# A change to a kernel

A Trainium2 kernel in Tile for eight cores. Each change is traced through the code before it is run; then its result is given, and at the end why.

## The inputs

From the reference program:

~~~python
kernel_name = 'mk_decoder_postln_d1_seqx_r8_390068'
~~~

The reference program's inputs, by name, type and shape, before any split over the cores:

~~~text
x: bfloat16 [4, 256, 128]
ctx_1024: bfloat16 [4, 256, 128]
L0_attn_qkv_w: bfloat16 [384, 128]
L0_attn_temperature: bfloat16 [16, 1, 1]
L0_attn_proj_w: bfloat16 [128, 128]
L0_attn_proj_b: bfloat16 [128]
L0_xattn_Wq: bfloat16 [128, 128]
L0_xattn_bq: bfloat16 [128]
L0_xattn_Wk: bfloat16 [128, 128]
L0_xattn_bk: bfloat16 [128]
L0_xattn_Wv: bfloat16 [128, 128]
L0_xattn_bv: bfloat16 [128]
L0_xattn_Er: bfloat16 [256, 8]
L0_ffn_router_w: bfloat16 [128, 8]
L0_ffn_router_b: bfloat16 [8]
L0_ffn_w1: bfloat16 [8, 128, 1024]
L0_ffn_b1: bfloat16 [8, 1024]
L0_ffn_w2: bfloat16 [8, 512, 128]
L0_ffn_b2: bfloat16 [8, 128]
~~~

## The kernel

This version passes the check below.

~~~python
import ml_dtypes
import numpy as np
import concourse.bass as bass
import concourse.tile as tile
from concourse import bass_isa, mybir
BF = mybir.dt.bfloat16
F32 = mybir.dt.float32
ALU = mybir.AluOpType
ACTF = mybir.ActivationFunctionType
from concourse.libnrt import CoreAddress, logical_to_physical_core_id
from concourse.replica_groups import get_dma_mask_from_physical
NEG = -1.0e30
TEMP_MIN = 1.0 / (8.0 * 75.0)
CROSS_LIM = 140.0
REL_SHARE = 2.6875
def input_shard_spec():
    return {
        "x": (("core_a", "core_b"), None, None),
        "ctx_1024": (("core_a", "core_b"), None, None),
    }
def _consts():
    p = np.arange(128)
    m4 = ((p[:, None] % 32) // 8 == np.arange(4)[None, :]) * 1.0
    m8 = ((p[:, None] % 64) // 8 == np.arange(8)[None, :]) * 1.0
    dm = (p[:, None] % 8 == 7 - np.arange(64)[None, :] // 8) * 1.0
    sel = (p[None, :] % 8 == 7 - p[:, None]) * 1.0
    wneg = np.where(p[:, None] <= np.arange(128)[None, :], 0.0, NEG)
    hind = (p[:, None] // 8 == np.arange(16)[None, :]) * 1.0
    bd = (p[:, None] // 8 == p[None, :] // 8) * 1.0
    rept = (p[:, None] == p[None, :] % 8) * 1.0
    eye = (p[:, None] == np.arange(64)[None, :] // 8) * 1.0
    return np.concatenate([m4, m8, dm, wneg, hind, bd, rept, sel, eye, REL_SHARE * hind], axis=1).astype(ml_dtypes.bfloat16)
def kernel(tc, ins, outs):
    nc = tc.nc
    ins = {k: v[tuple(slice(None) for _ in v.shape)] for k, v in ins.items()}
    out = outs[0][:, :, :]
    V, S, G, PE = nc.vector, nc.scalar, nc.gpsimd, nc.tensor
    ca_d = nc.inline_tensor(_consts(), name="const_a")
    zero_d = nc.inline_tensor(np.zeros((1, 1088), dtype=ml_dtypes.bfloat16), name="const_z")
    x, ctx = ins["x"], ins["ctx_1024"]
    half = nc.vector.partition_id() % 2
    half_g = nc.gpsimd.partition_id() % 2
    pid = nc.partition_id()
    totals = set()
    I32 = mybir.dt.int32
    ENG = [mybir.EngineType.DVE]
    with (
        tc.sbuf_pool(name="sb", bufs=1) as sb,
        tc.tile_pool(name="drp", bufs=1, space=bass.MemoryType.DRAM) as drp,
        tc.psum_pool(name="ps2", bufs=2) as ps2,
        tc.psum_pool(name="psa", bufs=1) as psa,
        tc.psum_pool(name="psb", bufs=1) as psb,
        tc.psum_pool(name="ps1", bufs=2) as ps1,
    ):
        cnt = [0]
        def T(shape, dt=BF, name=None):
            cnt[0] += 1
            return sb.tile(shape, dt, name=name or f"t{cnt[0]}")
        def PT(pool, shape, dt, tag):
            cnt[0] += 1
            return pool.tile(shape, dt, name=f"{tag}_{cnt[0]}", tag=tag)
        def P2(shape, dt=F32):
            return PT(ps2, shape, dt, "p2")
        def P1(shape, dt=F32):
            return PT(ps1, shape, dt, "p1")
        def PB(shape, dt=F32):
            return PT(psb, shape, dt, "pb")
        def PA(shape, dt=F32):
            return PT(psa, shape, dt, "pa")
        xin = T([128, 2, 128], name="xin")
        wqkv = T([128, 3, 128], name="wqkv")
        ca = T([128, 684], name="ca")
        temp = T([128, 16], name="temp")
        tempc = T([128, 1], F32, name="tempc")
        th16 = T([128, 16], F32, name="th16")
        w4 = T([128, 4, 128], name="w4")
        cin = T([128, 2, 128], name="cin")
        er8 = T([128, 3, 2, 64], name="er8")
        erp = drp.tile([1, 3136], BF, name="erp")
        rows = T([128, 4, 128], name="rows")
        bq8 = T([8, 128], name="bq8")
        rw = T([128, 8], name="rw")
        rbb = T([128, 8], name="rbb")
        b1 = T([128, 1024], name="b1")
        b2 = T([128, 128], name="b2")
        w1 = T([128, 8, 1024], name="w1")
        w2 = T([128, 8, 4, 128], name="w2")
        ident = T([128, 128], name="ident")
        epst = T([128, 1], F32, name="epst")
        eps4 = T([128, 1], F32, name="eps4")
        ident2 = T([128, 128], name="ident2")
        seen = T([128, 1], name="seen")
        junk = T([128, 3, 128], name="junk")
        junks = T([128, 4], F32, name="junks")
        onesb = T([128, 256], name="onesb")
        onesm = T([128, 128], name="onesm")
        v9 = T([128, 2, 16, 9], name="v9")
        v9x = T([128, 2, 16, 9], name="v9x")
        ert = T([128, 384], name="ert")
        didx = T([128, 2, 128, 2], name="didx")
        pidx = T([128, 1], F32, name="pidx")
        pt = T([128, 2, 16, 128], name="pt")
        ptx = T([128, 2, 16, 128], name="ptx")
        ohT = T([128, 128], name="ohT")
        identf = T([128, 128], F32, name="identf")
        ms = tc.manual_schedule(
            engines={
                mybir.EngineType.DVE,
                mybir.EngineType.Pool,
                mybir.EngineType.PE,
                mybir.EngineType.Activation,
                mybir.EngineType.SP,
            }
        )
        ms.__enter__()
        warm_p = P2([128, 2, 512])
        def warm(n, tile=None, w=128):
            for _ in range(n):
                PE.matmul(
                    (tile if tile is not None else warm_p[:, 0, 0:w]),
                    lhsT=onesb[:, 0:128],
                    rhs=onesb[:, 0:w],
                    start=True,
                    stop=True,
                    skip_group_check=True,
                )
        V.memset(onesb[:], 1.0)
        sp = nc.sync.dma_start
        gp_dma = nc.gpsimd.dma_start
        sp(out=xin[:], in_=x[0].rearrange("(t p) c -> p t c", p=128))
        wq3 = ins["L0_attn_qkv_w"].rearrange("(t p) c -> p t c", p=128)
        nc.scalar.dma_start(out=wqkv[:, 0, :], in_=wq3[:, 0, :])
        sp(out=wqkv[:, 1:3, :], in_=wq3[:, 1:3, :])
        S.preload_act_table_set("natural_log_exp_and_others")
        nc.scalar.dma_start(out=ca[:], in_=ca_d[:, :])
        t_in = ins["L0_attn_temperature"].flatten()
        sp(out=temp[:], in_=t_in.partition_broadcast(128))
        W4 = ("L0_xattn_Wk", "L0_xattn_Wv", "L0_xattn_Wq", "L0_attn_proj_w")
        nc.scalar.dma_start(out=cin[:], in_=ctx[0].rearrange("(t p) c -> p t c", p=128))
        sp(out=w4[:, 0, :], in_=ins[W4[0]])
        sp(out=w4[:, 2, :], in_=ins[W4[2]])
        sp(out=w4[:, 3, :], in_=ins[W4[3]])
        sp(out=w4[:, 1, :], in_=ins[W4[1]])
        G.memset(ident[:], 0.0)
        G.affine_select(
            out=ident[:],
            in_=ident[:],
            compare_op=ALU.not_equal,
            fill=1.0,
            base=0,
            pattern=[[-1, 128]],
            channel_multiplier=1,
        )
        ident = ident[:]
        V.memset(rows[:], 0.0)
        gp_dma(out=erp[:, 0:2048], in_=ins["L0_xattn_Er"].rearrange("r d -> (r d)").unsqueeze(0))
        gp_dma(out=erp[:, 2048:3136], in_=zero_d[:, :])
        BIAS = ("L0_attn_proj_b", "L0_xattn_bq", "L0_xattn_bk", "L0_xattn_bv")
        for i in (2, 1):
            gp_dma(out=rows[0:1, i, :], in_=ins[BIAS[i]].unsqueeze(0))
        for i in (0, 3):
            sp(out=rows[0:1, i, :], in_=ins[BIAS[i]].unsqueeze(0))
        er_ap = erp[:, :]
        for g in range(2):
            sp(out=er8[:, :, g, :], in_=bass.AP(er_ap.tensor, er_ap.offset, [[8, 128], [1024, 3], [1, 64]]))
        sp(out=bq8[:], in_=ins[BIAS[1]].partition_broadcast(8))
        m4, m8, dm, wneg = ca[:, 0:4], ca[:, 4:12], ca[:, 12:76], ca[:, 76:204]
        hind, bd, rept, sel = ca[:, 204:220], ca[:, 220:348], ca[0:8, 348:476], ca[0:8, 476:604]
        eye, hind_r = ca[0:8, 604:668], ca[:, 668:684]
        V.memset(b1[:], 0.0)
        V.memset(b2[:], 0.0)
        V.memset(v9[:], 1.0)
        V.memset(v9x[:], 1.0)
        warm(14)
        G.memset(epst[:], 1.0e-5)
        G.memset(eps4[:], 4.0e-5)
        G.memset(onesm[:], 1.0 / 128.0)
        G.iota(pidx[:], pattern=[[0, 1]], base=0, channel_multiplier=1, allow_small_or_imprecise_dtypes=True)
        sp(out=rw[:], in_=ins["L0_ffn_router_w"])
        sp(out=rbb[:], in_=ins["L0_ffn_router_b"].partition_broadcast(128))
        sp(out=b1[0:8, :], in_=ins["L0_ffn_b1"])
        sp(out=b2[0:8, :], in_=ins["L0_ffn_b2"])
        for q in range(4):
            e = slice(2 * q, 2 * q + 2)
            sp(out=w1[:, e, :], in_=ins["L0_ffn_w1"][e].rearrange("e c f -> c e f"))
        for e in range(8):
            sp(out=w2[:, e], in_=ins["L0_ffn_w2"][e].rearrange("(k f) d -> f k d", f=128))
        b_proj, b_q, b_k, b_v = (rows[:, i, :] for i in range(4))
        xT = T([128, 2, 128], name="xT")
        xo = T([128, 128], name="xo")
        wTq = T([128, 128], name="wTq")
        wTkv = T([128, 2, 128], name="wTkv")
        tinvc = T([128, 1], F32, name="tinvc")
        tmx = T([128, 1], F32, name="tmx")
        flag_s = T([128, 1], I32, name="flag_s")
        n2q = T([128, 1], F32, name="n2q")
        rq = T([128, 2], F32, name="rq")
        n2 = T([128, 2], F32, name="n2")
        lnn = T([128, 2], F32, name="lnn")
        rn = T([128, 2], F32, name="rn")
        kT = T([128, 256], name="kT")
        ktb = [T([128, 256], name=f"ktb{h}") for h in range(4)]
        qT = T([128, 128], name="qT")
        qu = T([128, 128], name="qu")
        dgq = T([128, 128], name="dgq")
        m4f = T([128, 4], F32, name="m4f")
        cT = T([128, 2, 128], name="cT")
        w4T = T([128, 4, 128], name="w4T")
        xT_p = P1([128, 2, 128], BF)
        for i in range(2):
            PE.transpose(xT_p[:, i, :], xin[:, i, :], ident)
        xTf = xT_p[:].rearrange("p a b -> p (a b)")
        V.tensor_copy(xo[:, 0:64], xTf[:, bass.ds(half * 64, 64)])
        V.tensor_copy(xo[:, 64:128], xTf[:, bass.ds(192 - half * 64, 64)])
        V.tensor_copy(xT[:], xT_p[:])
        wT_p = PA([128, 128], BF)
        PE.transpose(wT_p[:], wqkv[:, 0, :], ident)
        S.copy(wTq[:], wT_p[:])
        warm(2)
        wT2_p = P1([128, 2, 128], BF)
        for i in range(2):
            PE.transpose(wT2_p[:, i, :], wqkv[:, 1 + i, :], ident)
        V.tensor_copy(wTkv[:], wT2_p[:])
        q_p = PB([128, 128])
        PE.matmul(q_p[:], lhsT=xo[:], rhs=wTq[:], start=True, stop=True)
        S.activation(junk[:, 2, :], q_p[:], ACTF.Square, accum_out=n2q[:])
        S.copy(qu[:], q_p[:])
        V.tensor_reduce(tmx[:], temp[:], mybir.AxisListType.X, ALU.min, apply_absolute_value=True)
        V.tensor_scalar(n2q[:], n2q[:], 1.0e-24, None, ALU.max)
        V.scalar_tensor_tensor(th16[:], temp[:], 1.0, hind, ALU.mult, ALU.mult, accum_out=tempc[:])
        V.tensor_scalar(flag_s[:], tmx[:], TEMP_MIN, None, ALU.is_lt)
        V.reciprocal(tinvc[:], tempc[:])
        warm(4)
        kT_p = P1([128, 256])
        PE.matmul(kT_p[:], lhsT=wTkv[:, 0, :], rhs=xT[:], start=True, stop=True)
        kn_p = PA([128, 2, 128])
        for i in range(2):
            PE.matmul(kn_p[:, i], lhsT=xT[:, i, :], rhs=wTkv[:, 0, :], start=i == 0, stop=True, skip_group_check=True)
        v_p = P1([128, 2, 128])
        for i in range(2):
            PE.matmul(v_p[:, i], lhsT=xT[:, i, :], rhs=wTkv[:, 1, :], start=i == 0, stop=True, skip_group_check=True)
        warm(4)
        G.tensor_scalar(m4f[:], m4, tinvc[:], 2.0**17, ALU.mult, ALU.mult)
        S.activation(rq[:, 1:2], n2q[:], ACTF.Ln, scale=float(2.0**20))
        S.activation(rq[:, 0:1], rq[:, 1:2], ACTF.Exp, scale=-0.5)
        V.tensor_copy(kT[:], kT_p[:])
        for i in range(2):
            S.activation(junk[:, i, :], kn_p[:, i, :], ACTF.Square, accum_out=n2[:, i : i + 1])
        V.tensor_scalar(dgq[:], ident, rq[:, 0:1], None, ALU.mult)
        qT_p = PB([128, 128])
        PE.matmul(qT_p[:], lhsT=qu[:], rhs=dgq[:], start=True, stop=True)
        S.copy(qT[:], qT_p[:])
        for h in range(4):
            V.tensor_scalar(ktb[h][:], kT[:], m4f[:, h : h + 1], None, ALU.mult)
        G.tensor_scalar(n2[:], n2[:], 1.0e-24, None, ALU.max)
        S.activation(lnn[:], n2[:], ACTF.Ln, scale=float(2.0**20))
        S.activation(rn[:], lnn[:], ACTF.Exp, scale=-0.5)
        fs = nc.values_load(flag_s[0:1, 0:1], engines=ENG, min_val=0, max_val=1)
        w4T_p = P1([128, 4, 128], BF)
        cT_p = P1([128, 2, 128], BF)
        def partition_max(dst, src):
            n = src.shape[1]
            t = T([128, n], F32)
            V.transpose(t[:], src)
            r = T([128, n // 32], F32)
            V.tensor_reduce(r[:], t[:].rearrange("p (b i) -> p b i", i=32), mybir.AxisListType.X, ALU.max)
            m = T([32, n // 32], F32)
            V.tensor_copy(m[:], r[0:32])
            for a in range(1, 4):
                c = T([32, n // 32], F32)
                V.tensor_copy(c[:], r[32 * a : 32 * a + 32])
                V.tensor_tensor(m[:], m[:], c[:], ALU.max)
            V.tensor_copy(
                t[0:32].rearrange("p (b i) -> p b i", i=32), m[:].unsqueeze(2).broadcast_to([32, n // 32, 32])
            )
            V.transpose(dst[0:32], t[0:32])
            for a in range(1, 4):
                V.tensor_copy(dst[32 * a : 32 * a + 32], dst[0:32])
        st = {}
        def scores(gp, kt):
            s = P2([128, 2, 4, 128])
            for h in range(4):
                for gi in range(2):
                    r = slice(64 * gp + 32 * gi, 64 * gp + 32 * gi + 32)
                    PE.matmul(
                        s[:, gi, h],
                        lhsT=ktb[h][r, 128 * kt : 128 * kt + 128],
                        rhs=qT[r],
                        start=h == 0,
                        stop=True,
                        skip_group_check=True,
                    )
            st[gp, kt] = s[:].rearrange("p a h b -> p (a h b)")
        def true_max(gp):
            t = [st[gp, kt] for kt in range(2)]
            with tc.If(fs == 1):
                t0 = T([128, 1024], F32)
                mx = T([128, 1024], F32)
                ri = T([128, 2], F32)
                V.tensor_scalar(t0[:], t[0], rn[:, 0:1], None, ALU.mult)
                V.scalar_tensor_tensor(t0[:], t[1], rn[:, 1:2], t0[:], ALU.mult, ALU.max)
                partition_max(mx[:], t0[:])
                V.reciprocal(ri[:], rn[:, 0:2])
                for kt in range(2):
                    V.scalar_tensor_tensor(t0[:], t[kt], rn[:, kt : kt + 1], mx[:], ALU.mult, ALU.subtract)
                    V.tensor_scalar(t[kt], t0[:], ri[:, kt : kt + 1], None, ALU.mult)
        def exps(gp, kt):
            S.activation(
                pt[:, kt, 8 * gp : 8 * gp + 8, :].rearrange("p h i -> p (h i)"),
                st[gp, kt],
                ACTF.Exp,
                scale=rn[:, kt : kt + 1],
            )
        av = PA([128, 16, 9])
        def avs(gp, kt):
            for h in range(8 * gp, 8 * gp + 8):
                PE.matmul(
                    av[:, h, :],
                    lhsT=pt[:, kt, h, :],
                    rhs=v9[:, kt, h, :],
                    start=(gp, kt) == (0, 0) and h == 0,
                    stop=(gp, kt) == (1, 1) and h == 15,
                    skip_group_check=True,
                )
        ke = T([128, 2, 256], name="ke")
        exs = T([128, 3, 184], name="exs")
        kbd = T([128, 8, 256], name="kbd")
        wqc = T([128, 128], name="wqc")
        wpc = T([128, 128], name="wpc")
        xb = T([128, 128], name="xb")
        mk = T([128, 2, 64], name="mk")
        gbd = T([128, 128], name="gbd")
        prod = T([128, 512], name="prod")
        hm = T([128, 1], F32, name="hm")
        hok = T([128, 1], name="hok")
        flag_x = T([1, 1], I32, name="flag_x")
        rwc = T([128, 8], F32, name="rwc")
        def expand(eng, dst, src, mask):
            n = src.shape[0]
            for g in range(2):
                a = src[:, 64 * g : 64 * g + 64].rearrange("p (h d) -> p h d", h=8)
                eng.tensor_tensor(
                    dst[:, :, g],
                    a.unsqueeze(2).broadcast_to([n, 8, 8, 8]),
                    mask.rearrange("p (b d) -> p b d", b=8).unsqueeze(1).broadcast_to([n, 8, 8, 8]),
                    ALU.mult,
                )
        warm(4)
        scores(0, 0)
        scores(0, 1)
        for i in (0, 2, 3, 1):
            PE.transpose(w4T_p[:, i, :], w4[:, i, :], ident)
        for i in range(2):
            PE.transpose(cT_p[:, i, :], cin[:, i, :], ident)
        true_max(0)
        exps(0, 0)
        exps(0, 1)
        for i in range(2):
            V.tensor_copy(v9[:, i, :, 0:8], v_p[:, i, :].rearrange("p (h d) -> p h d", h=16))
        V.tensor_copy(w4T[:], w4T_p[:])
        V.tensor_copy(cT[:], cT_p[:])
        G.tensor_copy(mk[:, 0, :], wneg[:, bass.ds(half_g * 64, 64)])
        G.tensor_copy(mk[:, 1, :], wneg[:, bass.ds(64 - half_g * 64, 64)])
        bqx = T([8, 8, 2, 8, 8], name="bqx")
        expand(G, bqx, bq8[:], eye)
        warm(8, av[:].rearrange("p a b -> p (a b)")[:, 0:128])
        g_p = P1([128, 2, 128])
        PE.matmul(g_p[:, 1], lhsT=onesm[:], rhs=w4T[:, 2, :], start=True, stop=True)
        PE.matmul(g_p[:, 0], lhsT=b_q, rhs=b_q, start=True, stop=False)
        PE.matmul(g_p[:, 0], lhsT=w4T[:, 2, :], rhs=w4T[:, 2, :], start=False, stop=True)
        V.scalar_tensor_tensor(wqc[:], g_p[:, 1], -1.0, w4T[:, 2, :], ALU.mult, ALU.add)
        erT_p = PB([128, 3, 128], BF)
        for i in range(3):
            PE.transpose(erT_p[:, i, :], er8[:, i].rearrange("p g f -> p (g f)"), ident)
        scores(1, 0)
        kx_p = P1([128, 256])
        PE.matmul(kx_p[:], lhsT=b_k, rhs=onesb[:], start=True, stop=False)
        PE.matmul(kx_p[:], lhsT=w4T[:, 0, :], rhs=cT[:], start=False, stop=True)
        V.tensor_copy(ert[:], erT_p[:].rearrange("p a b -> p (a b)"))
        wp_p = PB([128, 129])
        warm(4, wp_p[:, 0:128])
        PE.matmul(wp_p[:, 0:128], lhsT=w4[:, 3, :], rhs=wqc[:], start=True, stop=True, skip_group_check=True)
        PE.matmul(wp_p[:, 128:129], lhsT=b_proj, rhs=onesb[:, 0:1], start=False, stop=True, skip_group_check=True)
        scores(1, 1)
        true_max(1)
        exps(1, 0)
        exps(1, 1)
        bpc = T([128, 1], F32, name="bpc")
        V.tensor_tensor(gbd[:], g_p[:, 0], bd, ALU.mult)
        V.tensor_copy(ke[:, 0, :], kx_p[:])
        V.tensor_copy(wpc[:], wp_p[:, 0:128])
        V.tensor_copy(bpc[:], wp_p[:, 128:129])
        G.tensor_tensor(
            kbd[:],
            ke[:, 0, :].unsqueeze(1).broadcast_to([128, 8, 256]),
            m8.unsqueeze(2).broadcast_to([128, 8, 256]),
            ALU.mult,
        )
        for i, o in enumerate((192 - half_g * 64, half_g * 64, half_g * 64 + 128)):
            G.tensor_copy(exs[:, i, :], ert[:, bass.ds(o, 184)])
        G.memset(ptx[:, 1, :, 0:64], 0.0)
        G.tensor_copy(identf[:], ident)
        G.tensor_scalar(ident2[:], ident, 2.0, None, ALU.mult)
        G.tensor_scalar(b2[:], b2[:], 2.0, None, ALU.mult)
        for e in range(4):
            G.tensor_scalar(didx[:, e // 2, :, e % 2], ident, float(e - 255), 255.0, ALU.mult, ALU.add)
        kr_p = P1([128, 256])
        PE.matmul(kr_p[:], lhsT=rept, rhs=ert[0:8, 0:256], start=True, stop=True)
        V.tensor_copy(ke[:, 1, :], kr_p[:])
        V.tensor_scalar(xb[:], xo[:], bpc[:], None, ALU.add)
        avs(0, 0)
        def mask(bank, i):
            PE.matmul(
                bank,
                lhsT=ident,
                rhs=mk[:, i, :].unsqueeze(2).broadcast_to([128, 64, 8]),
                start=True,
                stop=False,
                skip_group_check=True,
            )
        gk_p = P1([128, 512])
        warm(6, gk_p[:, 0:128])
        PE.matmul(gk_p[:], lhsT=gbd[:], rhs=ke[:], start=True, stop=True)
        V.tensor_tensor(prod[:], gk_p[:], ke[:].rearrange("p a b -> p (a b)"), ALU.mult)
        y1 = PB([128, 128])[:]
        PE.matmul(y1, lhsT=onesb[:, 0:128], rhs=b_proj, start=True, stop=False, skip_group_check=True)
        PE.matmul(y1, lhsT=xo[:], rhs=ident, start=False, stop=False, skip_group_check=True)
        avs(0, 1)
        avs(1, 0)
        qe00 = P2([128, 257])
        qe_p = {(0, 0): qe00[:, 0:256].rearrange("p (h i) -> p h i", h=4)}
        ok_p = qe00[0:1, 256:257]
        warm(3, qe00[:, 0:128])
        qe_p[0, 1] = P2([128, 4, 64])[:]
        def spread_bias(q, u):
            for hh in range(4):
                PE.matmul(
                    qe_p[q, u][:, hh, :],
                    lhsT=bqx[:, 4 * u + hh].rearrange("p g b d -> p (g b d)"),
                    rhs=sel[:, 0:64],
                    start=hh == 0,
                    stop=False,
                    skip_group_check=True,
                )
        avs(1, 1)
        vxt = P1([128, 320])
        vx_p, hk_p = vxt[:, 0:256].rearrange("p (k c) -> p k c", k=2), vxt[:, 256:320]
        for kt in range(2):
            PE.matmul(
                vx_p[:, kt, :], lhsT=onesb[:, 0:128], rhs=b_v, start=kt == 0, stop=False, skip_group_check=True
            )
            PE.matmul(
                vx_p[:, kt, :], lhsT=cT[:, kt, :], rhs=w4T[:, 1, :], start=False, stop=True, skip_group_check=True
            )
        for c in range(4):
            PE.matmul(
                hk_p[:, 16 * c : 16 * c + 16],
                lhsT=prod[:, 128 * c : 128 * c + 128],
                rhs=hind if c < 2 else hind_r,
                start=False,
                stop=True,
                skip_group_check=True,
            )
        for kt in range(2):
            S.copy(v9x[:, kt, :, 0:8], vx_p[:, kt, :].rearrange("p (h d) -> p h d", h=16))
        qn_p = P1([128, 128])
        PE.matmul(qn_p[:], lhsT=xb[:], rhs=wqc[:], start=True, stop=False)
        spread_bias(0, 0)
        spread_bias(0, 1)
        qb = T([128, 4, 64], name="qb")
        S.copy(qb[:], qe_p[0, 0])
        rl = T([128, 16], F32, name="rl")
        V.reciprocal(rl[:], av[:, :, 8])
        o1 = T([128, 16, 8], name="o1")
        V.tensor_tensor(o1[:], av[:, :, 0:8], rl[:].unsqueeze(2).broadcast_to([128, 16, 8]), ALU.mult)
        oT_p = PA([128, 128], BF)
        PE.transpose(oT_p[:], o1[:].rearrange("p h d -> p (h d)"), ident)
        oT = T([128, 128], name="oT")
        V.tensor_copy(oT[:], oT_p[:])
        V.tensor_reduce(hm[:], hk_p, mybir.AxisListType.X, ALU.max)
        V.tensor_scalar(hok[:], hm[:], CROSS_LIM, None, ALU.is_le)
        PE.matmul(y1, lhsT=oT[:], rhs=w4T[:, 3, :], start=False, stop=True, skip_group_check=True)
        PE.matmul(qn_p[:], lhsT=oT[:], rhs=wpc[:], start=False, stop=True)
        sxl = [P1([128, 64, 8])]
        PE.matmul(ok_p, lhsT=hok[:], rhs=onesb[:, 0:1], start=False, stop=True, skip_group_check=True)
        for _ in range(2):
            mask(sxl[0][:], 0)
        sxl.append(P1([128, 64, 8]))
        def ln_stats(src, bs=None, eps=epst):
            if bs is None:
                bs = T([128, 6], F32)
                V.bn_stats(bs[:], src)
            mv = T([128, 2], F32)
            V.bn_aggr(mv[:], bs[:])
            rs = T([128, 2], F32)
            S.activation(rs[:, 1:2], mv[:, 1:2], ACTF.Ln, bias=eps[:])
            S.activation(rs[:, 0:1], rs[:, 1:2], ACTF.Exp, scale=-0.5)
            return mv[:, 0:1], rs[:, 0:1]
        qnx = T([128, 128], name="qnx")
        S.copy(qnx[:], qn_p[:])
        bs1 = T([128, 6], F32, name="bs1")
        V.bn_stats(bs1[:], y1)
        y1s = T([128, 128], F32, name="y1s")
        S.copy(y1s[:], y1)
        mu1, rs1 = ln_stats(None, bs1[:])
        mask(sxl[1][:], 0)
        qne = T([128, 8, 2, 8, 8], name="qne")
        expand(V, qne, qnx[:], dm)
        qe_p[1, 1] = PB([128, 4, 64])[:]
        spread_bias(1, 1)
        qx_p = PA([128, 128])
        PE.matmul(qx_p[:], lhsT=b_q, rhs=onesb[:, 0:128], start=True, stop=False)
        dg = T([128, 128], name="dg")
        V.tensor_scalar(dg[:], ident, rs1, None, ALU.mult)
        V.tensor_scalar(flag_x[:], ok_p, 127.5, None, ALU.is_lt)
        fx = nc.values_load(flag_x[0:1, 0:1], engines=ENG, min_val=0, max_val=1)
        x1f = T([128, 128], F32, name="x1f")
        qxT = T([128, 128], name="qxT")
        qe = [T([128, 2, 8, 8, 4], name=f"qe{q}") for q in range(2)]
        def qk(bank, g, hh, kt, hi, first):
            r = slice(64 * g, 64 * g + 64)
            PE.matmul(
                bank[:, :, hh],
                lhsT=kbd[r, hh, 128 * kt : 128 * kt + 128],
                rhs=qxT[r, 64 * hi : 64 * hi + 64],
                start=first,
                stop=False,
                skip_group_check=True,
            )
        def rel(bank, g, seg, a, hi):
            r = slice(64 * g, 64 * g + 64)
            PE.matmul(
                bank[:, 8 * a : 8 * a + 8, :],
                lhsT=exs[r, seg, 56 - 8 * a : 56 - 8 * a + 128],
                rhs=qe[hi][r, :, a].rearrange("p u b h -> p b u h"),
                start=False,
                stop=a == 7,
                skip_group_check=True,
            )
        def slow_reduce(parts):
            t0 = T([128, 512], F32)
            mx = T([128, 512], F32)
            parts = [p.rearrange("p a b -> p (a b)") for p in parts]
            V.tensor_copy(t0[:], parts[0])
            for p in parts[1:]:
                V.tensor_tensor(t0[:], p, t0[:], ALU.max)
            partition_max(mx[:], t0[:])
            for p in parts:
                V.tensor_tensor(p, p, mx[:], ALU.subtract)
        def spread(q, u):
            for hh in range(4):
                PE.matmul(
                    qe_p[q, u][:, hh, :],
                    lhsT=qne[:, 4 * u + hh].rearrange("p g b d -> p (g b d)"),
                    rhs=dg[:, 64 * q : 64 * q + 64],
                    start=(q, u) == (1, 0) and hh == 0,
                    stop=True,
                    skip_group_check=True,
                )
        def take(q, u):
            dst = qe[q][:, u].rearrange("p a b h -> p h (a b)")
            if u:
                S.copy(dst, qe_p[q, u])
            elif q:
                V.tensor_tensor(dst, qe_p[q, u], qb[:], ALU.add)
            else:
                V.tensor_copy(dst, qe_p[q, u])
        isq8 = 1.0 / float(np.sqrt(8.0))
        PE.matmul(qx_p[:], lhsT=qnx[:], rhs=dg[:], start=False, stop=True)
        S.copy(qxT[:], qx_p[:])
        for u in range(2):
            spread(0, u)
            take(0, u)
        spread(1, 1)
        take(1, 1)
        qe_p[1, 0] = PA([128, 4, 64])[:]
        spread(1, 0)
        take(1, 0)
        for hh in range(8):
            for g in range(2):
                qk(sxl[g], g, hh, 0, 0, False)
        for a in range(8):
            for g in range(2):
                rel(sxl[g], g, 0, a, 0)
        with tc.If(fx == 1):
            for g in range(2):
                slow_reduce([sxl[g][:]])
        V.tensor_scalar(x1f[:], y1s[:], mu1, rs1, ALU.subtract, ALU.mult)
        for g in range(2):
            S.activation(
                ptx[:, 0, 8 * g : 8 * g + 8, 0:64].rearrange("p h i -> p i h"), sxl[g][:], ACTF.Exp, scale=isq8
            )
        sxh = P2([128, 2, 64, 8])
        for hh in range(8):
            for g in range(2):
                qk(sxh[:, g], g, hh, 0, 1, hh == 0)
        for a in range(8):
            for g in range(2):
                rel(sxh[:, g], g, 1, a, 1)
        sxk = P2([128, 2, 64, 8])
        for g in range(2):
            mask(sxk[:, g], 1)
        for hh in range(8):
            for g in range(2):
                qk(sxk[:, g], g, hh, 1, 1, False)
        for a in range(8):
            for g in range(2):
                rel(sxk[:, g], g, 2, a, 1)
        with tc.If(fx == 1):
            for g in range(2):
                slow_reduce([sxh[:, g], sxk[:, g]])
        rm_p = PA([128, 8])
        PE.matmul(rm_p[:], lhsT=onesm[:], rhs=rw[:], start=True, stop=True)
        V.scalar_tensor_tensor(rwc[:], rm_p[:], -1.0, rw[:], ALU.mult, ALU.add)
        V.tensor_copy(seen[:], didx[:, 1, 0:1, 1])
        x1T_p = PB([128, 128])
        PE.transpose(x1T_p[:], x1f[:], identf[:])
        x1T = T([128, 128], F32, name="x1T")
        V.tensor_copy(x1T[:], x1T_p[:])
        S.activation(
            ptx[:, 0, :, 64:128].rearrange("p (g h) i -> p g i h", g=2), sxh[:], ACTF.Exp, scale=isq8
        )
        for g in range(2):
            S.activation(
                ptx[:, 1, 8 * g : 8 * g + 8, 64:128].rearrange("p h i -> p i h"), sxk[:, g], ACTF.Exp, scale=isq8
            )
        wt = P2([128, 2, 512])
        def spare(n):
            for g in range(n):
                mask(wt[:, g % 2].rearrange("p (a b) -> p a b", b=8), 0)
        avx = [P1([128, 8, 9]), PA([128, 8, 9])]
        for kt in range(2):
            for g in range(2):
                for h in range(8):
                    PE.matmul(
                        avx[g][:, h, :],
                        lhsT=ptx[:, kt, 8 * g + h, :],
                        rhs=v9x[:, kt, 8 * g + h, :],
                        start=kt == 0 and h == 0,
                        stop=kt == 1 and h == 7,
                        skip_group_check=True,
                    )
        lg_p = PB([128, 8])
        PE.matmul(lg_p[:], lhsT=x1T[:], rhs=rwc[:], start=True, stop=False)
        spare(2)
        rlx = T([128, 16], F32, name="rlx")
        o2 = T([128, 16, 8], F32, name="o2")
        y2 = T([128, 128], F32, name="y2")
        bs2 = T([128, 2, 6], F32, name="bs2")
        def recip_half(g):
            V.reciprocal(rlx[:, 8 * g : 8 * g + 8], avx[g][:, :, 8])
        def norm_half(g):
            h = slice(8 * g, 8 * g + 8)
            V.tensor_tensor(
                o2[:, h], avx[g][:, :, 0:8], rlx[:, h].unsqueeze(2).broadcast_to([128, 8, 8]), ALU.mult
            )
        def add_half(g):
            c = slice(64 * g, 64 * g + 64)
            V.tensor_tensor(y2[:, c], o2[:, 8 * g : 8 * g + 8].rearrange("p h d -> p (h d)"), x1f[:, c], ALU.add)
        def stat_half(g):
            V.bn_stats(bs2[:, g], y2[:, 64 * g : 64 * g + 64])
        recip_half(0)
        norm_half(0)
        recip_half(1)
        add_half(0)
        norm_half(1)
        stat_half(0)
        add_half(1)
        stat_half(1)
        o2T_p = P1([128, 128])
        PE.transpose(o2T_p[:], o2[:].rearrange("p h d -> p (h d)"), identf[:])
        o2T = T([128, 128], F32, name="o2T")
        S.copy(o2T[:], o2T_p[:])
        mu, rs = ln_stats(None, bs2[:].rearrange("p a b -> p (a b)"))
        y2c = T([128, 128], F32, name="y2c")
        V.tensor_scalar(y2c[:], y2[:], mu, None, ALU.subtract)
        PE.matmul(lg_p[:], lhsT=o2T[:], rhs=rwc[:], start=False, stop=True)
        spare(4)
        lg = T([128, 8], F32, name="lg")
        V.scalar_tensor_tensor(lg[:], lg_p[:], rs, rbb[:], ALU.mult, ALU.add)
        x2b = T([128, 128], name="x2b")
        G.tensor_scalar(x2b[:], y2c[:], rs, None, ALU.mult)
        S.preload_act_table_set("exp_and_others")
        mx8 = T([128, 8], F32, name="mx8")
        V.max(mx8[:], lg[:])
        mi = T([128, 8], mybir.dt.uint16, name="mi")
        V.max_index(mi[:], mx8[:], lg[:])
        mib = T([128, 2], name="mib")
        G.tensor_copy(mib[:], mi[:, 0:1].broadcast_to([128, 2]))
        x2f = T([128, 128], F32, name="x2f")
        x2l = T([128, 128], name="x2l")
        G.tensor_scalar(x2f[:], y2c[:], rs, None, ALU.mult)
        G.tensor_tensor(x2l[:], x2f[:], x2b[:], ALU.subtract)
        D1 = T([128, 128, 2], name="D1")
        D0 = [T([128, 128], name=f"D0{e}") for e in range(2)]
        xm = [T([128, n, 128], name=f"xm{n}{q}") for q, n in enumerate((2, 2, 4))]
        mb = [T([128, 4, 128], name=f"mb{q}") for q in range(2)]
        am = [T([128, 8, 128], name=f"am{k}") for k in range(4)]
        mir = T([128, 128], name="mir")
        y3t = PA([128, 256])
        y3, mi_p = y3t[:, 0:128], y3t[:, 128:256]
        x2T_p = P2([128, 128], BF)
        x2T = T([128, 128], name="x2T")
        PE.transpose(x2T_p[:], x2b[:], ident)
        PE.matmul(y3, lhsT=ident2[:], rhs=x2b[:], start=True, stop=False, skip_group_check=True)
        PE.matmul(
            mi_p,
            lhsT=mib[:, 0:1].broadcast_to([128, 128]),
            rhs=ident,
            start=False,
            stop=True,
            skip_group_check=True,
        )
        S.copy(mir[:], mi_p)
        x0_p = [P1([128, 128]) for e in range(2)]
        for e in range(2):
            V.tensor_tensor(D0[e][:], didx[:, 0, :, e], mi[:, 0:1].broadcast_to([128, 128]), ALU.is_equal)
            PE.matmul(x0_p[e][:], lhsT=x2b[:], rhs=D0[e][:], start=True, stop=True)
            S.copy(xm[0][:, e], x0_p[e][:])
        x1_p = PB([128, 2, 128])
        V.tensor_tensor(D1[:], didx[:, 1], mib[:].unsqueeze(1).broadcast_to([128, 128, 2]), ALU.is_equal)
        PE.matmul(x1_p[:], lhsT=x2b[:], rhs=D1[:].rearrange("p t e -> p e t"), start=True, stop=True)
        S.copy(xm[1][:], x1_p[:])
        V.tensor_copy(x2T[:], x2T_p[:])
        def token_mask(i):
            V.tensor_scalar(mb[i // 4][:, i % 4], mir[:], float(i), None, ALU.is_equal)
        for i in range(4, 8):
            token_mask(i)
        V.tensor_tensor(xm[2][:], x2T[:].unsqueeze(1).broadcast_to([128, 4, 128]), mb[1][:], ALU.mult)
        V.tensor_scalar(ohT[:], mir[:], pidx[:], None, ALU.is_equal)
        for i in range(4):
            token_mask(i)
        hks = [P2([128, 2, 128]), P1([128, 2, 128])]
        def stage1(k, e):
            for ag in (1, 0):
                f = slice(512 * ag + 128 * k, 512 * ag + 128 * k + 128)
                PE.matmul(
                    hks[k][:, ag],
                    lhsT=w1[:, e, f],
                    rhs=xm[e // 2][:, e % 2] if e < 4 else xm[2][:, e - 4],
                    start=e == 0 and ag == 1,
                    stop=False,
                    skip_group_check=True,
                )
        def bias1(k):
            for ag in (1, 0):
                f = slice(512 * ag + 128 * k, 512 * ag + 128 * k + 128)
                PE.matmul(hks[k][:, ag], lhsT=b1[:, f], rhs=ohT[:], start=False, stop=True, skip_group_check=True)
        def gate(k):
            th = T([128, 128], name=f"th{k}")
            S.activation(th[:], hks[k][:, 1], ACTF.Tanh, scale=0.5)
            ac = T([128, 128], name=f"ac{k}")
            V.scalar_tensor_tensor(ac[:], th[:], 1.0, hks[k][:, 0], ALU.add, ALU.mult)
            for q in range(2):
                es = slice(4 * q, 4 * q + 4)
                V.tensor_tensor(am[k][:, es], ac[:].unsqueeze(1).broadcast_to([128, 4, 128]), mb[q][:], ALU.mult)
        for e in range(3):
            for k in range(2):
                stage1(k, e)
        for k in range(4):
            if k > 1:
                hks.append((P2 if k == 2 else P1)([128, 2, 128]))
            for e in range(3 if k < 2 else 0, 8):
                stage1(k, e)
            bias1(k)
            gate(k)
            if k == 0:
                PE.matmul(y3, lhsT=ident2[:], rhs=x2l[:], start=False, stop=False, skip_group_check=True)
        S.preload_act_table_set("natural_log_exp_and_others")
        PE.matmul(y3, lhsT=ohT[:], rhs=b2[:], start=False, stop=False, skip_group_check=True)
        for k in range(4):
            for e in range(8):
                PE.matmul(
                    y3,
                    lhsT=am[k][:, e],
                    rhs=w2[:, e, k],
                    start=False,
                    stop=k == 3 and e == 7,
                    skip_group_check=True,
                )
        mu, rs = ln_stats(y3, eps=eps4)
        y3c = T([128, 128], F32, name="y3c")
        V.tensor_scalar(y3c[:], y3, mu, None, ALU.subtract)
        fin = T([128, 128], name="fin")
        V.tensor_scalar(fin[:], y3c[:], rs, None, ALU.mult)
        ms.__exit__(None, None, None)
        gat = nc.dram_tensor("gat", [1024, 128], BF)
        ga = gat[:, :]
        with tc.collective(replica_groups=[list(range(8))], shared_outs=[ga], sems=1) as cc:
            (recv,) = cc.sems
            total = 0
            for arm in tc.SwitchCoreId([mybir.EngineType.Pool]):
                r = arm.logical % 8
                b, hf = r // 2, r % 2
                dst_logical = arm.logical - r
                dst = logical_to_physical_core_id(dst_logical, arm.node_id_4)
                mask = get_dma_mask_from_physical(int(arm) % 128, dst)
                lo = 256 * b + 64 * hf
                hi = 256 * b + 192 - 64 * hf
                cc.remote_dma(
                    bass.AP(ga.tensor, ga.offset + lo * 128, [[(hi - lo) * 128, 2], [128, 64], [1, 128]]),
                    fin[:],
                    remote_sem=recv,
                    pid=CoreAddress.from_physical(dst).pnc,
                    routing_id=arm.pa.rid,
                    dma_engine_mask=mask,
                )
                if r == 0:
                    total = 0
                    for q in range(8):
                        src = logical_to_physical_core_id(dst_logical + q, arm.node_id_4)
                        total += get_dma_mask_from_physical(src, dst).bit_count()
                    totals.add(total)
            total = max(totals)
            with tc.If(pid == 0):
                cc.wait_inc(recv, total, acquire=[ga])
                nc.sync.dma_start(out=out.rearrange("b s c -> (b s) c"), in_=ga)
~~~

## The check

Each version is built for the chip and then run in the instruction-level simulator with its race detector on. The run must end, and the outputs must be finite and agree with the reference within bounds. A version can fail by a data race, a semaphore race, a deadlock, NaN or inf, wrong values, a read of memory that it has not written, or a refusal by the build. The simulator fills memory that was never written with NaN and refuses most reads of bytes that still belong to an earlier tile. Tile gives a tile its slot at its first write; tiles of one tag take their slots in the order in which the code first writes them, while other ready work may be reordered; a deadlock over slots is found when the kernel is built. The race detector takes semaphore waits and drains, with what follows from them, as order. Queue order serves between TensorE's matmuls and transposes, except in the row-tile case below; on another engine it does not order a compute instruction's write after an earlier compute instruction's read, whatever the distance. It also counts as data races, when nothing orders them, two engines on one PSUM bank and 32-partition quadrant, reads included; two matmuls from different row tiles of one tiling mode into one bank and quadrant; and two Pool instructions in which different Q7 cores both read or both write the same 16 partitions, the cores being counted from each operand's start partition. A wait on an engine's compute instruction covers its earlier compute instructions. Most reads of SBUF or PSUM bytes last written under another tensor's name are refused, padding included.

## Change 1, to the kernel above

~~~diff
--- before.py
+++ after.py
@@ -497,7 +497,10 @@
             S.activation(rs[:, 0:1], rs[:, 1:2], ACTF.Exp, scale=-0.5)
             return mv[:, 0:1], rs[:, 0:1]
         qnx = T([128, 128], name="qnx")
-        S.copy(qnx[:], qn_p[:])
+        S.copy(
+            qnx[:].rearrange("p (h g d) -> p g h d", h=8, g=2),
+            qn_p[:].rearrange("p (g h d) -> p g h d", g=2, h=8),
+        )
         bs1 = T([128, 6], F32, name="bs1")
         V.bn_stats(bs1[:], y1)
         y1s = T([128, 128], F32, name="y1s")
@@ -505,15 +508,27 @@
         mu1, rs1 = ln_stats(None, bs1[:])
         mask(sxl[1][:], 0)
         qne = T([128, 8, 2, 8, 8], name="qne")
-        expand(V, qne, qnx[:], dm)
+        def widen(h, n):
+            V.tensor_tensor(
+                qne[:, h : h + n].rearrange("p h g b d -> p (h g) b d"),
+                qnx[:, 16 * h : 16 * (h + n)]
+                .rearrange("p (e d) -> p e d", d=8)
+                .unsqueeze(2)
+                .broadcast_to([128, 2 * n, 8, 8]),
+                dm.rearrange("p (b d) -> p b d", b=8).unsqueeze(1).broadcast_to([128, 2 * n, 8, 8]),
+                ALU.mult,
+            )
+        widen(0, 4)
+        widen(4, 2)
+        V.tensor_scalar(flag_x[:], ok_p, 127.5, None, ALU.is_lt)
         qe_p[1, 1] = PB([128, 4, 64])[:]
         spread_bias(1, 1)
         qx_p = PA([128, 128])
         PE.matmul(qx_p[:], lhsT=b_q, rhs=onesb[:, 0:128], start=True, stop=False)
         dg = T([128, 128], name="dg")
         V.tensor_scalar(dg[:], ident, rs1, None, ALU.mult)
-        V.tensor_scalar(flag_x[:], ok_p, 127.5, None, ALU.is_lt)
-        fx = nc.values_load(flag_x[0:1, 0:1], engines=ENG, min_val=0, max_val=1)
+        widen(6, 2)
+        fx = nc.values_load(flag_x[0:1, 0:1], engines=ENG)
         x1f = T([128, 128], F32, name="x1f")
         qxT = T([128, 128], name="qxT")
         qe = [T([128, 2, 8, 8, 4], name=f"qe{q}") for q in range(2)]
@@ -534,7 +549,7 @@
                 lhsT=exs[r, seg, 56 - 8 * a : 56 - 8 * a + 128],
                 rhs=qe[hi][r, :, a].rearrange("p u b h -> p b u h"),
                 start=False,
-                stop=a == 7,
+                stop=a == 3 + 4 * (seg != 1),
                 skip_group_check=True,
             )
         def slow_reduce(parts):
@@ -566,25 +581,25 @@
             else:
                 V.tensor_copy(dst, qe_p[q, u])
         isq8 = 1.0 / float(np.sqrt(8.0))
-        PE.matmul(qx_p[:], lhsT=qnx[:], rhs=dg[:], start=False, stop=True)
+        PE.matmul(qx_p[:], lhsT=qnx[:].rearrange("p (h g d) -> p g h d", h=8, g=2), rhs=dg[:], start=False, stop=True)
         S.copy(qxT[:], qx_p[:])
         for u in range(2):
             spread(0, u)
             take(0, u)
         spread(1, 1)
         take(1, 1)
+        for hh in range(8):
+            for g in range(2):
+                qk(sxl[g], g, hh, 0, 0, False)
+        for a in range(8):
+            for g in range(2):
+                rel(sxl[g], g, 0, a, 0)
+        with tc.If(fx == 1):
+            for g in range(2):
+                slow_reduce([sxl[g][:]])
         qe_p[1, 0] = PA([128, 4, 64])[:]
         spread(1, 0)
         take(1, 0)
-        for hh in range(8):
-            for g in range(2):
-                qk(sxl[g], g, hh, 0, 0, False)
-        for a in range(8):
-            for g in range(2):
-                rel(sxl[g], g, 0, a, 0)
-        with tc.If(fx == 1):
-            for g in range(2):
-                slow_reduce([sxl[g][:]])
         V.tensor_scalar(x1f[:], y1s[:], mu1, rs1, ALU.subtract, ALU.mult)
         for g in range(2):
             S.activation(
@@ -594,7 +609,7 @@
         for hh in range(8):
             for g in range(2):
                 qk(sxh[:, g], g, hh, 0, 1, hh == 0)
-        for a in range(8):
+        for a in (4, 5, 6, 7, 0, 1, 2, 3):
             for g in range(2):
                 rel(sxh[:, g], g, 1, a, 1)
         sxk = P2([128, 2, 64, 8])
~~~

### Trace

1. The diff, hunk by hunk.
 - `qnx` is stored as (h g d); `qn_p` is still read as (g h d).
 - `expand(V, qne, …)` becomes `widen(0, 4)`, `widen(4, 2)` and, after `dg`, `widen(6, 2)`. The `flag_x` write moves ahead of the `PB` tile `qe_p[1, 1]`. `values_load` for `fx` loses its bounds.
 - `rel` takes `stop=a == 3 + 4 * (seg != 1)`.
 - The `qx_p` matmul reads `qnx` through a permuted stationary view. The `sxl` scores and the first `If(fx == 1)` move ahead of `qe_p[1, 0] = PA(...)`, `spread(1, 0)` and `take(1, 0)`.
 - The `sxh` loop visits a = 4, 5, 6, 7, 0, 1, 2, 3.

2. Layout of `qnx`. The old column was 64g+8h+d and the new one is 16h+8g+d. The copy's output view `"p (h g d) -> p g h d"` has steps 8, 16, 1 with counts 2, 8, 8. Its input view has steps 64, 8, 1 with the same counts. For g=1, h=3, d=2, the source is 64+24+2=90 and the destination is 48+8+2=58. All 128 columns are written once. ScalarE may read fp32 PSUM and write bf16 SBUF. This is a true permutation.

3. Does `widen` produce what `expand` did? `qne` has shape [128, 8, 2, 8, 8], with h step 128 and g step 64, so (h g) merges into e with step 64.
 - `widen(0, 4)`: columns 0:64 of `qnx`, 8 values of e, writes h=0..3.
 - `widen(4, 2)`: columns 64:96, 4 values of e, writes h=4, 5.
 - `widen(6, 2)`: columns 96:128, 4 values of e, writes h=6, 7.
 
 At e=7 (h=3, g=1) the input is column 56+d, which step 2 shows to be (g=1, h=3, d). The mask `dm` is indexed by (b, d) as before. Each output has three free dims (2n, 8, 8) and both inputs match. The product is the former one, element by element.

4. Could a reader reach heads 6 and 7 before `widen(6, 2)`? The readers are `spread` calls: u=0 reads hh 0..3 and u=1 reads 4..7. All come later in the code than `widen(6, 2)`, so the tracked write covers them. The `spread_bias(1, 1)` placed between reads `bqx` and `sel`, not `qne`. No stale head is possible.

5. The stationary view for `qx_p`. Its column order is g, h, d through steps 8, 16, 1, so output partition 64g+8h+d receives column 16h+8g+d. That is the partition order `qxT` had, and `kbd[r, …]` with r = 64g.. agrees with it. Is the operand legal? Partitions come from dim 0 with a one-row step, and the later dims are element steps along the partition, which is the form the Trainium skill's SBUF page gives. The count is 128 columns and the dtype is bf16. A fast weight load's 32-column chunk would be h=0..3 of one g. The skill states no prohibition of a multi-dim stationary pattern, but its fast-weight-load row speaks of packed or strided chunks, so a small build doubt stays. Moving operands in this kernel already use three free dims; most stationary ones are flattened to one.

6. The flag. `ok_p` is column 256 of `qe00`. `spread_bias(0, 0)` starts bank 0 at hh=0, and column 256 stays clear afterwards. The `ok_p` matmul with `start=False` then overwrites. It is issued before both masks. The moved DVE read comes after it in the code and needs only that write. `spread(0, 0)`, the next TensorE writer of that bank, is later and waits for the read. The DVE read and ACT's `S.copy(qb[:], qe_p[0, 0])` share a bank and are serialized, since Tile orders same-bank pairs of two engines. One value is still written to `flag_x[0, 0]` before the load.

7. Does the load need its bounds? The value is the result of `is_lt`, 0 or 1 in int32, and its use is only `tc.If(fx == 1)`; no address is formed from it. The printed lines show no range required for a compare, and `pid == 0` is compared without a range supplied by the kernel. The default of the omitted arguments is not printed.

8. Slots of `pa`, one buffer. Order before: `oT_p`, `qx_p`, `qe_p[1, 0]`, `rm_p`. Order after: the same. The first write of `qe_p[1, 0]` is `spread(1, 0)` with `start=True` at hh=0, and it needs `S.copy(qxT[:], qx_p[:])` done. `qxT` was already required by the `qk` calls in front of it on TensorE. `rm_p` needs `take(1, 0)`, which is issued before it. No wait points backwards.

9. Can the moved score block run where it now stands? `qk(sxl[g], …, hi=0)` reads `kbd` and `qxT[:, 0:64]`, both written earlier. `rel(…, 0, a, 0)` reads `qe[0]` at u=0 and u=1, filled by `take(0, 0)` and `take(0, 1)`. `qe[1]` is first used by the `sxh` loop, which follows `take(1, 0)`. `sxl` holds `p1` slots opened by `mask` with `start=True`, and `qk` adds with `first=False`. Heads g=0 and g=1 sit in different row halves but write separate banks `sxl[0]` and `sxl[1]`.

10. The `If` crossing. With fx=0 the block is skipped. With fx=1, `slow_reduce` modifies `sxl` on DVE after the last `rel`, and the exps follow. TensorE's `spread(1, 0)` writes the `pa` bank, which the block does not touch. `take(1, 0)` reads that bank and `qb`, written long before by ACT. DVE then runs `x1f` from `y1s`, `mu1`, `rs1`, unchanged.

11. Stop flags. For seg 0 and 2, `seg != 1` is True, giving a==7, the last of `range(8)`. For seg 1 it is False, giving a==3. The new order ends 1, 2, 3, so the last matmul per bank carries the stop. First trip a=4 writes rows 32:40 with `exs` offset 24:152; middle a=7 uses 0:128; last a=3 uses 32:160. All lie within 184. `qk(…, hh == 0)` wrote all 512 columns of each bank earlier, so every `rel` adds. The sum changes order only between disjoint columns, hence not at all.

12. Waits on DVE: `widen(0, 4)` and `widen(4, 2)` need `qnx` from ACT; flag needs `ok_p`; `dg` needs `rs1`, whose Ln and Exp are ahead on ACT. TensorE's `mask(sxl[1][:], 0)` needs `qn_p`'s slot, freed by the `qnx` copy. No cycle forms.

13. Weighing: layouts, coverage, slots, flags and order all close. The riskiest new access is the permuted stationary read of `qnx`; steps 2 and 5 close its values with `"p (h g d) -> p g h d"` on both the write and the read. The residue is the builder's view of that operand and of the bare `values_load`. The forecast is a pass.

Verdict before the run: it passes the check (chance of passing: 84 in 100).

### Result

The version was refused by the build.

~~~text
AssertionError: matmul: the stationary operand (lhsT) lowers to [[128, 128], [8, 2], [16, 8], [1, 8]], which must be a [K, M] pattern with exactly one free dimension (got 4 dims including the partition dim); slice or rearrange lhsT so its free dims merge (the compiler back end: "RHS AP can only have one free dimension")
~~~

## Trying a fix

The message gives the lowered `lhsT` as partition pair [128, 128] followed by [8, 2], [16, 8], [1, 8]: g, h and d of `qnx[:].rearrange("p (h g d) -> p g h d", h=8, g=2)`. The steps 8, 16, 1 do not merge, while a stationary operand may have one free dimension. The changed `qx_p` matmul is therefore refused; step 5 left this as only a small doubt. A plain `qnx[:]` would build, but would put `qxT` in h, g, d order against `kbd`. `widen` needs that order, since its (h g) merges only there. One repair supplies contiguous g, h, d columns beside `qnx`: a second copy of `qn_p` in its own order. No other printed `lhsT` has free dimensions that fail to merge.

~~~diff
--- before.py
+++ after.py
@@ -502,4 +502,6 @@
             qn_p[:].rearrange("p (g h d) -> p g h d", g=2, h=8),
         )
+        qng = T([128, 128], name="qng")
+        S.copy(qng[:], qn_p[:])
         bs1 = T([128, 6], F32, name="bs1")
         V.bn_stats(bs1[:], y1)
@@ -582,5 +584,5 @@
                 V.tensor_copy(dst, qe_p[q, u])
         isq8 = 1.0 / float(np.sqrt(8.0))
-        PE.matmul(qx_p[:], lhsT=qnx[:].rearrange("p (h g d) -> p g h d", h=8, g=2), rhs=dg[:], start=False, stop=True)
+        PE.matmul(qx_p[:], lhsT=qng[:], rhs=dg[:], start=False, stop=True)
         S.copy(qxT[:], qx_p[:])
         for u in range(2):
~~~

`qng` lowers to one free run of 128 columns in g, h, d order, with the same bf16 rounding, so `qxT` keeps its rows. The copy precedes `mask(sxl[1][:], 0)`, which waits for both reads of `qn_p` before it takes the slot. The tile adds 256 bytes per partition. What remains is a fault that the early refusal hid, most likely at the bare `values_load`; a pass is expected. Chance of passing: 85 in 100.

The patched version passed the check.

The pass confirms that the flat `lhsT=qng[:]` is accepted and the values agree, with the (h g d) layout, the three `widen` calls and the bare `values_load` all kept; it was not run on a chip. The patch cures the fault for the check. It gives up one tile and one more ScalarE copy, which `mask(sxl[1][:], 0)` must also wait for. The moved score block and the new `rel` order were tested only together with the rest.

## Why change 1 failed

The rule comes from the message: a stationary operand must lower to a [K, M] pattern "with exactly one free dimension". It concerns the pattern alone, so a correct permutation with the right number of columns is still refused, and the assertion fires before any program exists. Before the change, `qnx` was stored in the order in which the matmul needed its columns, so the flat `lhsT=qnx[:]` met the rule.

The new layout serves `widen` and the old order serves the matmul. With two readers that want different orders, the patched version stores both and leaves each read simple.

On a chip. The build refuses this version, so no program exists and nothing reaches a chip.

The trace in hindsight. Step 5 went wrong. It asked "Is the operand legal?" and answered with the SBUF page's rule on partitions, which concerns dim 0, while the refusal concerns the number of free dims of a stationary operand. From "packed or strided chunks", a description of weight loading, it drew only "a small build doubt", although the pattern it had written out has three free dims that do not merge. Its remark that most stationary operands are "flattened to one" was the clue, left unfinished: multi-dim patterns that do not merge stood only on `rhs`, and the strides it wrote down made this the first such `lhsT`.

Step 13 is right that steps 2 and 5 close the operand's values, but it carried the unsettled legality along as "residue" and forecast a pass. Its other residue, the bare `values_load`, did no harm: the patched version keeps it and passes.

To carry over. When a change gives a matmul's `lhsT` a new view, for instance one that undoes a permuted SBUF layout, write out the view's steps and counts and check that they merge into one free dimension; nested patterns accepted on `rhs` do not show that `lhsT` takes them.
